# A change to a kernel

A Trainium2 kernel in raw Bass. Each change is traced through the code before it is run; then its result is given, and at the end why.

## The inputs

The reference program's inputs, by name, type and shape:

~~~text
x: float32 [64, 64, 128]
ctx_1024: float32 [64, 64, 128]
L0_attn_Wq: float32 [128, 64]
L0_attn_Wk: float32 [128, 16]
L0_attn_Wv: float32 [128, 32]
L0_attn_Wp: float32 [128, 128]
L0_attn_bp: float32 [128]
L0_xattn_igate_kernel: float32 [384, 8]
L0_xattn_igate_bias: float32 [8]
L0_xattn_fgate_kernel: float32 [384, 8]
L0_xattn_fgate_bias: float32 [8]
L0_xattn_outnorm_weight: float32 [8, 16]
L0_ffn_ternary_weight: int32 [128, 128]
L0_ffn_bias: float32 [128]
L0_ffn_act_scale: float32 []
L1_attn_Wqkv_w: float32 [384, 128]
L1_attn_Wqkv_b: float32 [384]
L1_attn_out_w: float32 [128, 128]
L1_attn_out_b: float32 [128]
L1_xattn_w_q: float32 [128, 128]
L1_xattn_b_q: float32 [128]
L1_xattn_w_k: float32 [128, 128]
L1_xattn_b_k: float32 [128]
L1_xattn_w_v: float32 [128, 128]
L1_xattn_b_v: float32 [128]
L1_xattn_w_o: float32 [128, 128]
L1_xattn_b_o: float32 [128]
L1_ffn_Wg: float32 [8, 128]
L1_ffn_W1: float32 [8, 341, 128]
L1_ffn_W2: float32 [8, 341, 128]
L1_ffn_W3: float32 [8, 128, 341]
~~~

## The kernel

This version passes the check below. Parts that the changes do not touch are left out, as marked.

~~~python
from contextlib import ExitStack
import concourse.bass as bass
from concourse import mybir
ALU = mybir.AluOpType
ACT = mybir.ActivationFunctionType
AX = mybir.AxisListType
F32 = mybir.dt.float32
BF16 = mybir.dt.bfloat16
U32 = mybir.dt.uint32
P = 128
SEQ = 64
TPC = 4
CW = TPC * P
NCH = 8
NT = NCH * TPC
# ... lines 16 to 26 left out
W_Q, W_CQ, W_K, W_CK, W_V, W_BV, W_O, W_BO, W_N = 0, 256, 512, 768, 896, 1024, 1152, 1408, 1536
# ... lines 28 to 35 left out
class Chain:
    def __init__(self, eng, sem):
        self.eng, self.sem, self.base, self.n = eng, sem, 0, 0
    def at(self, base):
        self.base, self.n = base, 0
    def link(self, ins):
        ins.then_inc(self.sem, 1)
        self.n += 1
        self.eng.wait_ge(self.sem, self.base + self.n)
def over_chunks(eng, chain, lens, prologue, body, epilogue=None):
    first, each = lens
    if chain:
        chain.at(0)
    prologue()
    body(0, 0, True)
    if chain:
        assert chain.n == first, (chain.n, first)
    with eng.Fori(0, (NCH - 2) // 2) as it:
        for u in range(2):
            if chain:
                chain.at(it * (2 * each) + (u * each + first))
            body(it * 2 + (1 + u), (1 + u) % 2, True)
            if chain:
                assert chain.n == each, (chain.n, each)
    if chain:
        chain.at((NCH - 2) * each + first)
    body(NCH - 1, (NCH - 1) % 2, False)
    if epilogue:
        epilogue()
def behind(c, u, i, lag, steps, what):
    k = i - lag
    if k >= 0:
# ... lines 68 to 73 stand in the diff
NP_ = len(MP)
MSLOT = {(0, 1): "x", (1, 0): "pre", (2, 0): "cum", (2, 1): "a", (3, 0): "v", (3, 1): "m"}
class Attn:
    def __init__(self, name, reps, scale, mask, kv_ctx, first):
        self.name, self.reps, self.scale, self.mask, self.kv_ctx, self.first = name, reps, scale, mask, kv_ctx, first
        self.steps = reps * TPC
        self.on_dve = ("k0", "k1", "v", "q0", "q1") if first else ("v",) if reps > 1 else ("v", "q1")
        self.phases = ["x"] + (["ctx"] if first else []) + ["k0", "k1", "v", "q0", "q1"]
        if reps > 1:
            self.slots = {(0, 1): "x", (1, 0): "k0", (2, 1): "out", (3, 0): "k1", (4, 0): "v", (5, 0): "q0", (6, 0): "q1"}
        else:
            self.slots = {(0, 1): "x", (1, 0): "k0", (1, 1): "k1", (2, 0): "v", (2, 1): "out", (3, 0): "q0", (3, 1): "q1"}
            if first:
                self.slots.update({(0, 0): "x", (0, 1): "ctx"})
        def order(prev, more):
            uses = []
            for i in range(self.steps):
                for at in (0, 1):
                    ph = self.slots.get((i, at))
                    if ph == "out" and prev or ph not in (None, "out") and more:
                        uses.append(ph)
            return uses
        self.orders = {"first": order(False, True), "mid": order(True, True), "last": order(True, False)}
    def base(self, c):
        n = len(self.phases)
# ... lines 99 to 101 left out
    def use(self, c, key):
        kind = "first" if is_first(c) else "last" if isinstance(c, int) and c == NCH - 1 else "mid"
        return self.base(c) + self.orders[kind].index(key)
    def prep(self, c, phase):
        if is_first(c):
            return self.phases.index(phase)
        return self.use(c - 1, phase)
    def tail(self):
        return self.base(NCH - 1) + len(self.orders["last"])
def decoder(nc, x_in, ctx_in, c32, c16, attn_w, ml_w, ffn_w, ffn_t, ffn_s, moe_g, moe_w1, moe_w2, moe_w3, out):
# ... lines 112 to 114 left out
    with ExitStack() as stack:
# ... lines 116 to 121 left out
        wts = [sb(f"wts{i}", [P, W_N]) for i in range(3)]
# ... lines 123 to 149 left out
        rstd = sb("rstd", [P, NT])
# ... lines 151 to 154 left out
        psX = stack.enter_context(nc.psum_tensor("psX", [P, CW], F32))
# ... lines 156 to 190 left out
        ctx_st = [vm[:, i, :, :, :].rearrange("p t j k -> p (t j k)")[:, 0:CW] for i in range(2)]
# ... lines 192 to 199 left out
        stages = [Attn("a0", 1, 0.5, 1, False, True),
                  Attn("a1", 3, 8 ** -0.5, 0, False, False),
                  Attn("a2", 1, 8 ** -0.5, None, True, False)]
        S = {}
        for st in stages:
            S[st.name] = {k: sem(f"{st.name}_{k}") for k in (
                "x_in0", "x_in1", "staged", "x_norm", "x_kept", "mix_full", "mix_free", "k_spread0", "k_spread1", "score", "shifted", "prob",
                "recip", "scaled", "turned", "turned_out", "ctx_full", "ctx_done", "stat", "rstd", "dve")}
        M = {k: sem(f"m_{k}") for k in (
            "x_norm", "x_kept", "mix_full", "mix_free", "k_spread0", "k_spread1", "gate_abs", "gate_exp", "gate_ln", "gate_lf",
            "score", "decay", "prod", "turned", "turned_out", "ctx_full", "ctx_done", "nm", "enm", "a_up", "cum_up",
            "pool", "summed", "stat", "rstd", "dve", "var")}
        F = {k: sem(f"f_{k}") for k in (
            "x_norm", "x_kept", "x_turned", "quant", "out", "taken", "stat", "rstd", "dve")}
        G = {k: sem(f"g_{k}") for k in (
            "x_norm", "x_kept", "x_turned", "x_up", "logit", "logit_up", "shift", "exp", "w_in", "h1", "sil", "h2", "hid",
            "out", "taken", "var", "rstd", "dve", "normed", "stored", "fin")}
# ... lines 217 to 220 left out
        def _(sp):
            for dst, src in ((cst, c32), (wts[0], attn_w[0]), (cmask, c16)):
                sp.dma_start(dst[:, :], src).then_inc(w_first, 16)
            raw = [vm[:, i, :, :, :].rearrange("p t j k -> p (t j k)")[:, 0:CW].rearrange("p (n d) -> p n d", n=TPC)
                   for i in range(2)]
            def keys(st, c, u):
                s = S[st.name]
                need(sp, s["score"], c * (2 * st.steps) - 2 * st.steps)
                sp.wait_ge(s["mix_free"], st.prep(c, "k1") + 1)
                for hh in range(8):
                    rows = slice(16 * hh, 16 * hh + 16)
                    sp.dma_start(kbd[u][rows, :, hh, :], kd[rows, u, :, :]).then_inc(s[f"k_spread{u}"], 16)
            def load(st, c, u):
                s = S[st.name]
                if not (isinstance(c, int) and c < 2):
                    sp.wait_ge(s["mix_full"], st.prep(c - 2, "ctx") + 1)
                    sp.wait_ge(s["x_kept"], c * 2 - 2)
                sp.dma_start(xs[:, u, :].rearrange("p (n d) -> p n d", n=TPC),
                             x_t[:, bass.ts(c, TPC), :]).then_inc(s[f"x_in{u}"], 16)
                sp.dma_start(raw[u], ctx_t[:, bass.ts(c, TPC), :]).then_inc(s[f"x_in{u}"], 16)
            st = stages[0]
            load(st, 0, 0)
            load(st, 1, 1)
            for dst, src in ((wts[1], attn_w[1]), (wts[2], attn_w[2]), (mlw, ml_w), (ffw, ffn_w), (fft, ffn_t), (mog, moe_g), (w3, moe_w3)):
                sp.dma_start(dst[:, :], src).then_inc(w_in, 16)
            sp.dma_start(scl[:, 0:1], ffn_s).then_inc(w_in, 16)
            sp.wait_ge(zeroed, ZEROED)
            keys(st, 0, 0)
            load(st, 2, 0)
            keys(st, 1, 1)
            load(st, 3, 1)
            keys(st, 2, 0)
            with sp.Fori(0, (NCH - 4) // 2) as it:
                for u in range(2):
                    load(st, it * 2 + (4 + u), u)
                    keys(st, it * 2 + (3 + u), 1 - u)
            keys(st, NCH - 1, 1)
            sp.wait_ge(S["a0"]["score"], 2 * stages[0].steps * NCH)
            def ml_keys(c, u):
                need(sp, M["score"], (c - 1) * TPC)
                for h in range(8):
                    rows = slice(16 * h, 16 * h + 16)
                    sp.dma_start(kbd[u][rows, 0, h, :], ctxT[rows, bass.ts(c, CW)]).then_inc(M[f"k_spread{u}"], 16)
# ... lines 264 to 272 stand in the diff
            sp.dma_start(w2v, moe_w2).then_inc(G["w_in"], 16)
            def store(c):
                sp.wait_ge(G["normed"], c + 1)
                sp.dma_start(out_t[:, bass.ts(c, TPC), :],
                             xres[:, bass.ts(c, TPC), :]).then_inc(G["stored"], 16)
            with sp.Fori(0, NCH) as c:
                store(c)
            sp.wait_ge(G["stored"], 16 * NCH)
        @block.gpsimd
        def _(g):
# ... lines 283 to 285 left out
            def rstd_of(c, stat, done):
                g.wait_ge(stat, c + 1)
                g.tensor_tensor(rstd[:, bass.ts(c, TPC)], mv[:, bass.ts(c, TPC), 1], cst[:, C_HALF:C_HALF + TPC],
                                ALU.pow).then_inc(done, 1)
            def keep(c, u, s, bias):
                g.wait_ge(s["x_norm"], c + 1)
                dst = xres[:, bass.ts(c, TPC), :]
                src = xs[:, u, :].rearrange("p (n d) -> p n d", n=TPC)
                if bias is None:
                    g.tensor_copy(dst, src).then_inc(s["x_kept"], 1)
                else:
                    g.tensor_tensor(dst, src, spread(bias.unsqueeze(1), [P, TPC, P]), ALU.add).then_inc(s["x_kept"], 1)
            def stage(c, u, dst, free, done):
                if free is not None:
                    g.wait_ge(*free)
                g.tensor_copy(dst[u], ctxT[:, bass.ts(c, CW)]).then_inc(done, 1)
            def later_operands():
                g.wait_ge(w_in, N_W)
                for i in (1, 2):
                    g.tensor_scalar(wts[i][:, W_K:W_V], wts[i][:, W_K:W_V], stages[i].scale, None, ALU.mult).then_inc(scaled, 1)
                g.tensor_tensor(mlw[:, 16:32], mlw[:, 16:32], mlw[:, 32:48], ALU.add).then_inc(scaled, 1)
                g.tensor_scalar(fftf[:, :], fft[:, :], -1.0, None, ALU.add).then_inc(tern_f, 1)
                g.wait_ge(S["a0"]["mix_full"], stages[0].prep(NCH - 1, "ctx") + 1)
                g.memset(vm[:, :, :, :, :], 0.0).then_inc(M["cum_up"], 1)
                g.wait_ge(M["cum_up"], 1)
# ... lines 311 to 326 stand in the diff
                                    spread(bias.unsqueeze(1), [P, TPC, P]), ALU.add).then_inc(s["x_kept"], 2)
                def divide(n, i):
                    g.wait_ge(s["recip"], n + 1)
                    for h in range(HALVES):
                        p = prob[i % 2][:, h * CW:(h + 1) * CW].rearrange("p (a k) -> p a k", a=8)
                        g.tensor_tensor(p, p, spread(recip[i % 2][:, 8 * h:8 * h + 8].unsqueeze(2), [P, 8, SEQ]),
                                        ALU.mult).then_inc(s["scaled"], 1)
                def body(c, u, more):
                    for i in range(st.steps):
                        behind(c, u, i, 1, st.steps, lambda n, uu, k: divide(n, k))
                        if i == 0 and more:
                            if st.first:
                                keep_first(c + 1, 1 - u)
                            else:
                                if st.kv_ctx:
                                    stage(c + 1, 1 - u, ctx_st, None if is_first(c) else (s["mix_full"], st.base(c)), s["staged"])
                                keep(c + 1, 1 - u, s, bias)
                        if i == 3 and not is_first(c):
                            rstd_of(c - 1, s["stat"], s["rstd"])
                    if st.first and not more:
# ... lines 347 to 352 stand in the diff
            chain = Chain(g, M["pool"])
            def ml_finish(c, u):
# ... lines 355 to 360 left out
                g.wait_ge(M["x_kept"], c + 1)
                g.tensor_tensor(xres[:, bass.ts(c, TPC), :], h3, xres[:, bass.ts(c, TPC), :], ALU.add).then_inc(M["summed"], 1)
                rstd_of(c, M["stat"], M["rstd"])
            def ml_body(c, u, more):
                if more:
                    stage(c + 1, 1 - u, kvst, None if is_first(c) else (M["mix_full"], (c + 1) * NP_), M["a_up"])
                    keep(c + 1, 1 - u, M, None)
                if not is_first(c):
                    ml_finish(c - 1, 1 - u)
            g.wait_ge(S["a0"]["mix_free"], stages[0].prep(NCH - 1, "ctx") + 1)
            for u in range(2):
                g.wait_ge(S["a0"][f"k_spread{u}"], 128 * NCH // 2)
            over_chunks(g, chain, (0, 3), lambda: [stage(0, 0, kvst, None, M["a_up"]), keep(0, 0, M, None)],
                        ml_body, lambda: ml_finish(NCH - 1, 1))
            def ff_body(c, u, more):
                if more:
# ... lines 377 to 385 stand in the diff
        @block.tensor
        def _(pe):
# ... lines 388 to 392 left out
            def values(src, wv):
                for t in range(TPC):
                    for h2 in range(2):
                        for b in range(2):
                            o = t * P + b * SEQ
# ... lines 398 to 404 stand in the diff
                    if ph == "x":
                        if st.first:
                            pe.wait_ge(s[f"x_in{u}"], of_parity(c, u, 32))
                        else:
                            pe.wait_ge(s["x_norm"], c + 1)
                        mm = turn_chunk(u, xs[:, u, :])
                    elif ph == "ctx":
                        mm = turn_chunk(u, ctx_st[u])
                    elif ph[0] in "kq":
                        if st.first and ph[0] == "k" and is_first(c):
                            pe.wait_ge(w_scaled, 1)
                        w = (W_K if ph[0] == "k" else W_Q) + P * int(ph[1])
                        src = ctxT[:, bass.ts(c, CW)] if st.kv_ctx and ph[0] == "k" else xT[:, u, :]
                        mm = pe.matmul(psX[:, :], wt[:, w:w + P], src, start=True, stop=True)
                    else:
                        if st.kv_ctx:
# ... lines 421 to 426 stand in the diff
                    if not (is_first(c) and i < 2):
                        pe.wait_ge(s["prob"], n - 1)
# ... lines 429 to 439 left out
                    for h in range(HALVES):
                        if i == 0:
                            pe.wait_ge(s["mix_free"], st.prep(c, f"q{h}") + 1)
# ... lines 443 to 447 left out
                        mm.then_inc(s["score"], 1)
# ... lines 449 to 455 left out
                def mix(n, u, i, c=None):
                    if i == 0:
                        pe.wait_ge(s["mix_free"], st.prep(c, "v") + 1)
# ... lines 459 to 467 left out
                def project(u, steps, use):
                    need(pe, s["mix_free"], use)
                    pe.wait_ge(s["ctx_done"], steps)
                    for t in range(TPC):
                        for h in range(HALVES):
                            mm = pe.matmul(psX[:, t * P:(t + 1) * P], q[:, u, h, t * P:(t + 1) * P],
                                           wt[:, W_O + h * P:W_O + (h + 1) * P], start=h == 0, stop=h == 1)
                    mm.then_inc(s["mix_full"], 1)
                def slot(c, u, i, at, more):
                    ph = st.slots.get((i, at))
                    if ph == "out" and not is_first(c):
                        project(1 - u, c * st.steps, st.use(c, "out"))
                    elif ph not in (None, "out") and more:
                        prepare(c + 1, 1 - u, ph)
                def body(c, u, more):
                    for i in range(st.steps):
                        score(c, u, i)
                        behind(c, u, i, 3, st.steps, lambda n, uu, k: mix(n, uu, k, c))
                        slot(c, u, i, 0, more)
                        behind(c, u, i, 2, st.steps, lambda n, uu, k: turn(n, k))
# ... lines 488 to 499 stand in the diff
                need(pe, M["mix_free"], n)
                if ph == "x":
                    pe.wait_ge(M["x_norm"], c + 1)
                    mm = turn_chunk(u, xs[:, u, :])
                elif ph == "v":
                    mm = values(kvst[u], cst[:, C_PV:C_PV + P])
                elif ph == "pre":
                    pe.wait_ge(M["a_up"], c + 1)
                    for t in range(TPC):
                        o = psX[:, t * 16:(t + 1) * 16]
                        pe.matmul(o, xT[:, u, t * P:(t + 1) * P], mlw[:, 0:16], start=True, stop=False)
                        mm = pe.matmul(o, kvst[u][:, t * P:(t + 1) * P], mlw[:, 16:32], start=False, stop=True)
                elif ph == "cum":
                    pe.wait_ge(M["gate_lf"], c + 1)
                    mm = pe.matmul(psX[:, 0:32], cst[:, C_CUM:C_CUM + P], lf.rearrange("p t g -> p (t g)"), start=True, stop=True)
                elif ph == "a":
                    mm = pe.transpose(psX[0:32, 0:P], agate, ident)
                else:
                    mm = pe.transpose(psX[:, 0:P], gT[:, P:2 * P], ident)
                mm.then_inc(M["mix_full"], 1)
            def ml_score(c, u, t):
# ... lines 521 to 523 left out
                if t == 0:
                    pe.wait_ge(M["mix_free"], (c + 1) * NP_ - 2)
# ... lines 526 to 540 left out
                if t == 0:
                    pe.wait_ge(M["mix_free"], (c + 1) * NP_)
                mm = pe.matmul(dec, ident, spread(negM[u][:, t, :].unsqueeze(2), [P, 8, SEQ]), start=False, stop=True,
                          skip_group_check=True)
                mm.then_inc(M["score"], 1)
# ... lines 546 to 558 left out
            def ml_body(c, u, more):
                for i in range(TPC):
                    ml_score(c, u, i)
                    behind(c, u, i, 1, TPC, lambda n, uu, k: ml_turn(n, k))
                    if more and (i, 0) in MSLOT:
                        ml_prepare(c + 1, 1 - u, MSLOT[i, 0])
                    behind(c, u, i, 2, TPC, ml_mix)
                    if more and (i, 1) in MSLOT:
                        ml_prepare(c + 1, 1 - u, MSLOT[i, 1])
# ... lines 568 to 573 left out
            over_chunks(pe, None, (0, 0), lambda: [ml_prepare(0, 0, ph) for ph in MP], ml_body, ml_epilogue)
            pe.wait_ge(tern_f, 1)
            pe.wait_ge(M["mix_free"], NCH * NP_)
            pe.transpose(psX[:, 0:P], fftf[:, :], ident).then_inc(tern_T, 1)
            def ff_turn(c, u):
                pe.wait_ge(F["x_norm"], c + 1)
                if not (isinstance(c, int) and c < 2):
                    pe.wait_ge(F["quant"], c - 1)
                for t in range(TPC):
                    mm = pe.transpose(psS[u][:, t * P:(t + 1) * P], xs[:, u, t * P:(t + 1) * P], ident)
                mm.then_inc(F["x_turned"], 1)
            def ff_body(c, u, more):
                pe.wait_ge(F["quant"], c + 1)
                need(pe, F["taken"], c)
                for t in range(TPC):
                    mm = pe.matmul(psV[:, t * P:(t + 1) * P], xT[:, u, t * P:(t + 1) * P], ffT[:, :], start=True, stop=True)
                mm.then_inc(F["out"], 1)
# ... lines 591 to 598 stand in the diff
                    pe.wait_ge(G["x_up"], (c - 1) * 2)
                for t in range(TPC):
                    mm = pe.transpose(psS[u][:, t * P:(t + 1) * P], xs[:, u, t * P:(t + 1) * P], ident)
                mm.then_inc(G["x_turned"], 1)
            def g_body(c, u, more):
                pe.wait_ge(G["x_up"], c * 2 + 1)
                need(pe, G["logit_up"], c)
                for t in range(TPC):
                    mm = pe.matmul(psX[:, t * NEXP:(t + 1) * NEXP], xT[:, u, t * P:(t + 1) * P], mog[:, :], start=True, stop=True)
                mm.then_inc(G["logit"], 1)
                if more:
                    g_turn(c + 1, 1 - u)
            over_chunks(pe, None, (0, 0), lambda: g_turn(0, 0), g_body)
            NU = NEXP * 3
            pe.wait_ge(G["w_in"], 32)
            pe.wait_ge(G["x_up"], 2 * NCH)
            def hidden(c, k, first):
                e, p = divmod(k, 3)
                n = c * NU + k
# ... lines 618 to 643 left out
            expert_chunk(0, True)
            with pe.Fori(1, NCH) as c:
                expert_chunk(c, False)
# ... lines 647 to 653 stand in the diff
                        return
                    act.wait_ge(s["mix_full"], st.prep(c, ph) + 1)
                    if ph == "x":
                        ins = act.copy(xT[:, u, :], psX[:, :])
                    elif ph == "ctx":
                        ins = act.copy(ctxT[:, bass.ts(c, CW)], psX[:, :])
                    elif ph[0] == "k":
                        h = int(ph[1])
                        if h == 0 and not (isinstance(c, int) and c < 2):
                            act.wait_ge(s[f"k_spread{u}"], of_parity(c - 2, u, 128))
                        o = W_CK + h * SEQ
                        ins = act.activation(kd[:, u, h, :], psX[:, :], ACT.Identity, bias=wt[:, o:o + 1])
                    else:
                        h = int(ph[1])
                        for b in range(2):
                            o = W_CQ + (h * 2 + b) * SEQ
                            ins = act.activation(
                                q[:, u, h, :].rearrange("p (t b k) -> p t b k", t=TPC, b=2)[:, :, b, :],
# ... lines 672 to 677 stand in the diff
                    if not (is_first(c) and i < 2):
                        act.wait_ge(s["turned"], n - 1)
                    act.activation(prob[i % 2], psS[i % 2][:, :], ACT.Exp).then_inc(s["prob"], 1)
# ... lines 681 to 694 left out
                def slot(c, u, i, at, more):
                    ph = st.slots.get((i, at))
                    if more and ph not in (None, "out"):
                        prepare(c + 1, 1 - u, ph)
                def body(c, u, more):
                    for i in range(st.steps):
                        behind(c, u, i, 3, st.steps, context)
                        slot(c, u, i, 0, more)
                        behind(c, u, i, 2, st.steps, lambda n, uu, k: turned(n, k, is_first(c) and k < 2))
                        exps(c, i)
# ... lines 705 to 715 stand in the diff
                n = c * NP_ + MP.index(ph)
                if ph == "x":
                    act.wait_ge(M["mix_full"], n + 1)
                    act.copy(xT[:, u, :], psX[:, :]).then_inc(M["mix_free"], 1)
                elif ph == "pre":
                    act.wait_ge(M["gate_abs"], c + 1)
                    act.activation(flog, fabs, ACT.Exp).then_inc(M["gate_exp"], 1)
                    act.wait_ge(M["gate_exp"], c + 1)
                    act.activation(flog, flog, ACT.Ln, bias=1.0).then_inc(M["gate_ln"], 1)
                elif ph == "m":
                    act.wait_ge(M["nm"], c + 1)
                    act.activation(enm[u], enm[u], ACT.Exp).then_inc(M["enm"], TPC)
# ... lines 728 to 732 left out
            def ml_decay(c, t):
                n = c * TPC + t
                act.wait_ge(M["score"], n + 1)
# ... lines 736 to 738 left out
            def ml_body(c, u, more):
                for i in range(TPC):
                    ml_decay(c, i)
                    behind(c, u, i, 1, TPC, lambda n, uu, k: ml_turned(n, k, is_first(c) and k < 2))
                    for ph in (("x",), ("pre",), (), ("m",))[i]:
                        if more:
# ... lines 745 to 752 stand in the diff
                act.copy(ctxT[:, bass.ts(c, CW)], psS[u][:, 0:CW]).then_inc(G["x_up"], 1)
            g_body(0, 0)
            with act.Fori(0, 3) as it:
                for u in range(2):
                    g_body(it * 2 + (1 + u), (1 + u) % 2)
            g_body(NCH - 1, 1)
# ... lines 759 to 773 left out
        def _(dve):
            dve.memset(kbd[0][:, :, :, :], 0.0).then_inc(zeroed, 1)
            dve.wait_ge(w_first, 48)
            dve.tensor_scalar(wts[0][:, W_K:W_V], wts[0][:, W_K:W_V], stages[0].scale, None, ALU.mult).then_inc(w_scaled, 1)
            dve.wait_ge(zeroed, ZEROED)
            def normalise(c, u, s, prev):
                dve.wait_ge(prev, c + 1)
                if not (isinstance(c, int) and c < 2):
                    dve.wait_ge(s["x_kept"], c - 1)
                for t in range(TPC):
                    n = c * TPC + t
                    ins = dve.tensor_scalar(xs[:, u, t * P:(t + 1) * P], xres[:, n, :], mv[:, n, 0:1],
                                            rstd[:, bass.ts(n, 1)], ALU.subtract, ALU.mult)
                ins.then_inc(s["x_norm"], 1)
# ... lines 788 to 798 left out
            def values_out(u, wv, s):
                src = psX[:, :].rearrange("p (t b j d) -> p t b j d", t=TPC, b=2, j=8)
                for h2 in range(2):
                    rows = slice(h2 * SEQ, (h2 + 1) * SEQ)
                    for b in range(2):
                        o = h2 * 16 + b * 8
                        bv = wv[rows, h2 * SEQ:(h2 + 1) * SEQ].rearrange("p (j d) -> p j d", j=8)
# ... lines 806 to 814 stand in the diff
                    if ph not in st.on_dve:
                        return
                    dve.wait_ge(s["mix_full"], st.prep(c, ph) + 1)
                    if ph[0] == "k":
                        h = int(ph[1])
                        if h == 0 and not (isinstance(c, int) and c < 2):
                            dve.wait_ge(s[f"k_spread{u}"], of_parity(c - 2, u, 128))
                        ck = wt[:, W_CK + h * SEQ:W_CK + (h + 1) * SEQ]
                        dve.tensor_tensor(kd[:, u, h, :].rearrange("p (b k) -> p b k", b=8),
                                          psX[:, :].rearrange("p (b k) -> p b k", b=8),
                                          spread(ck.unsqueeze(1), [P, 8, SEQ]), ALU.add).then_inc(s["mix_free"], 1)
                    elif ph[0] == "q":
                        h = int(ph[1])
                        for b in range(2):
                            o = W_CQ + (h * 2 + b) * SEQ
                            cq = wt[:, o:o + SEQ]
                            ins = dve.scalar_tensor_tensor(
                                q[:, u, h, :].rearrange("p (t b k) -> p t b k", t=TPC, b=2)[:, :, b, :],
                                psX[:, :].rearrange("p (t b k) -> p t b k", t=TPC, b=2)[:, :, b, :],
                                cst[:, C_MB + b:C_MB + b + 1], spread(cq.unsqueeze(1), [P, TPC, SEQ]), ALU.mult, ALU.add)
# ... lines 835 to 840 stand in the diff
                        dve.wait_ge(s["score"], c * (2 * st.steps) + (2 * i + h + 1))
                        ins = dve.tensor_reduce(rmax[i % 2][:, 8 * h:8 * h + 8], sc[:, 8 * h:8 * h + 8, :], AX.X, ALU.max)
# ... lines 843 to 849 left out
                def residual(c, use):
                    dve.wait_ge(s["x_kept"], c * 2 + 2 if st.first else c + 1)
                    dve.wait_ge(s["mix_full"], use + 1)
                    dve.tensor_tensor(xres[:, bass.ts(c, TPC), :], psX[:, :].rearrange("p (n d) -> p n d", n=TPC),
                                      xres[:, bass.ts(c, TPC), :], ALU.add).then_inc(s["mix_free"], 1)
                    dve.wait_ge(s["mix_free"], use + 1)
                    moments(chain, c, s["stat"])
                def slot(c, u, i, at, more):
# ... lines 858 to 860 left out
                    elif ph not in (None, "out") and more:
                        prepare(c + 1, 1 - u, ph)
                def body(c, u, more):
                    for i in range(st.steps):
                        if i == 0 and more:
                            prepare(c + 1, 1 - u, "norm")
                        shift(c, i)
                        slot(c, u, i, 0, more)
# ... lines 869 to 878 stand in the diff
                n = c * NP_ + MP.index(ph) if ph in MP else None
                if ph == "norm":
                    normalise(c, u, M, S["a0"]["rstd"])
# ... lines 882 to 884 left out
                if ph in ("norm", "lf", "x"):
                    return
                dve.wait_ge(M["mix_full"], n + 1)
                if ph == "v":
# ... lines 889 to 894 left out
                    ins.then_inc(M["mix_free"], 1)
                elif ph == "pre":
                    dve.tensor_tensor(pre, psX[:, 0:64].rearrange("p (t g) -> p t g", t=TPC),
                                      spread(mlw[:, 48:64].unsqueeze(1), [P, TPC, 16]), ALU.add).then_inc(M["mix_free"], 1)
                    dve.wait_ge(M["mix_free"], n + 1)
                    dve.scalar_tensor_tensor(fabs, pre[:, :, 8:16], -1.0, pre[:, :, 8:16], ALU.mult, ALU.min).then_inc(M["gate_abs"], 1)
                elif ph == "cum":
                    chain.link(dve.tensor_copy(cum, psX[:, 0:32]))
                    dve.tensor_tensor(agate.rearrange("p (t g) -> p t g", t=TPC), pre[:, :, 0:8],
                                      cum.rearrange("p (t g) -> p t g", t=TPC), ALU.subtract).then_inc(M["mix_free"], 1)
                elif ph == "a":
# ... lines 906 to 909 left out
                    dve.tensor_tensor(abd[0:32, u, :, :, :], spread(a4, [32, 2, 8, SEQ]), spread(d4, [32, 2, 8, SEQ]),
                                      ALU.mult).then_inc(M["mix_free"], 1)
                else:
                    dve.tensor_scalar(negM[u], psX[:, 0:32].rearrange("p (t g) -> p t g", t=TPC), -1.0, None,
                                      ALU.mult).then_inc(M["mix_free"], 1)
                    dve.wait_ge(M["mix_free"], n + 1)
# ... lines 916 to 946 left out
            def ml_moments(c):
                dve.wait_ge(M["summed"], c + 1)
# ... lines 949 to 960 stand in the diff
                        ml_prepare(c + 1, 1 - u, MSLOT[i, 1])
                    behind(c, u, i, 2, TPC, ml_ctx)
                    if more and i < 3 and (i, 1) in MSLOT:
                        ml_prepare(c + 1, 1 - u, MSLOT[i, 1])
                    if more and i == 1:
                        ml_prepare(c + 1, 1 - u, "lf")
# ... lines 967 to 970 left out
            def ff_weights():
                dve.wait_ge(w_in, N_W)
                scale, finite = Chain(dve, scl_done), scl[:, 3:4]
# ... lines 974 to 990 left out
            over_chunks(dve, chain, (3 + 3 + 8, 3 + 16 + 5 + 2),
                        lambda: [ml_prepare(0, 0, ph) for ph in ("norm", "x", "pre", "lf", "cum", "a", "v", "m")],
                        ml_body, ml_epilogue)
            chain = Chain(dve, F["dve"])
            def ff_quantise(c, u):
                dve.wait_ge(F["x_turned"], c + 1)
                qn = tmp[:, u, :]
                chain.link(dve.tensor_scalar(qn, psS[u][:, 0:CW], scl[:, 2:3], ROUND, ALU.mult, ALU.add))
                chain.link(dve.tensor_scalar(qn, qn, -ROUND, 127.0, ALU.add, ALU.min))
                dve.tensor_scalar(xT[:, u, :], qn, -127.0, scl[:, 1:2], ALU.max, ALU.mult).then_inc(F["quant"], 1)
# ... lines 1001 to 1006 stand in the diff
                                  xres[:, bass.ts(c, TPC), :], ALU.add).then_inc(F["taken"], 1)
                dve.wait_ge(F["taken"], c + 1)
                moments(chain, c, F["stat"])
# ... lines 1010 to 1018 stand in the diff
                    dve.wait_ge(G["x_turned"], c - 1)
                    dve.wait_ge(G["x_kept"], c - 1)
                for t in range(TPC):
                    n = c * TPC + t
# ... lines 1023 to 1028 stand in the diff
            def g_body(c, u, more):
                if more:
                    g_norm(c + 1, 1 - u)
# ... lines 1032 to 1038 stand in the diff
            dve.tensor_tensor(gate[:, :, :], gl, each(gm), ALU.subtract).then_inc(G["shift"], 1)
            chain.link(dve.tensor_tensor(g1, g1, iota, ALU.mult))
            chain.link(dve.tensor_reduce(gn, g1, AX.X, ALU.max))
# ... lines 1042 to 1055 left out
            fin = Chain(dve, G["fin"])
            def take(c, e, first):
                dve.wait_ge(G["out"], c * NEXP + e + 1)
                if first and e == 0:
                    dve.wait_ge(G["x_kept"], NCH)
# ... lines 1061 to 1071 left out
            def out_norm(c):
                dve.wait_ge(G["rstd"], c + 1)
                for t in range(TPC):
                    n = c * TPC + t
                    ins = dve.tensor_scalar(xres[:, n, :], xres[:, n, :], mv[:, n, 0:1], rstd[:, bass.ts(n, 1)],
# ... lines 1077 to 1102 left out
def kernel(**inputs):
# ... lines 1104 to 1114 left out
    def blob(wq, bq, wk, bk, wv, bv, wo, bo):
# ... lines 1116 to 1127 left out
        b[:, W_BO:W_BO + P] = np.broadcast_to(bo, (P, P))
# ... lines 1129 to 1200 left out
~~~

## The check

Each version is built for the chip and then run in the instruction-level simulator with its race detector on. The run must end, and the outputs must be finite and agree with the reference within bounds. A version can fail by a data race, a semaphore race, a deadlock, NaN or inf, wrong values, a read of memory that it has not written, or a refusal by the build. The simulator fills memory that was never written with NaN and refuses most reads of bytes that still belong to an earlier tile.

## Change 1, to the kernel above

~~~diff
--- before.py
+++ after.py
@@ -68,6 +68,10 @@
         what(c * steps + k, u, k)
     elif not is_first(c):
         what(c * steps + k, 1 - u, k + steps)
+def before_next(prepare, *phases):
+    if prepare:
+        for ph in phases:
+            prepare(0, 0, ph)
 def is_first(c):
     return isinstance(c, int) and c == 0
 MP = ["x", "pre", "cum", "a", "v", "m"]
@@ -264,9 +268,11 @@
             sp.wait_ge(S["a0"]["mix_free"], stages[0].prep(NCH - 1, "ctx") + 1)
             over_chunks(sp, None, (0, 0), lambda: ml_keys(0, 0),
                         lambda c, u, more: ml_keys(c + 1, 1 - u) if more else None)
-            for st, before, n in ((stages[1], M["score"], NCH * TPC), (stages[2], S["a1"]["score"], 2 * stages[1].steps * NCH)):
-                sp.wait_ge(before, n)
-                over_chunks(sp, None, (0, 0), lambda: keys(st, 0, 0),
+            for st, before, n in ((stages[1], M["score"], TPC), (stages[2], S["a1"]["score"], 2 * stages[1].steps)):
+                sp.wait_ge(before, n * (NCH - 1))
+                keys(st, 0, 0)
+                sp.wait_ge(before, n * NCH)
+                over_chunks(sp, None, (0, 0), lambda: None,
                             lambda c, u, more: keys(st, c + 1, 1 - u) if more else None)
             sp.wait_ge(S["a2"]["score"], 2 * stages[2].steps * NCH)
             sp.dma_start(w1v, moe_w1).then_inc(G["w_in"], 16)
@@ -311,16 +317,16 @@
                 for h2 in range(2):
                     g.memset(vm[h2 * SEQ:(h2 + 1) * SEQ, :, :, :, 64 + h2], 1.0).then_inc(M["cum_up"], 1)
                 g.wait_ge(M["cum_up"], 3)
-            def attention(st, wt):
+            def attn_start(st, wt):
+                if st.kv_ctx:
+                    stage(0, 0, ctx_st, None, S[st.name]["staged"])
+                keep(0, 0, S[st.name], wt[:, W_BO:W_BO + P])
+            def attention(st, wt, start_next=None):
                 s = S[st.name]
                 bias = wt[:, W_BO:W_BO + P]
                 def prologue():
                     if st.first:
                         keep_first(0, 0)
-                    else:
-                        if st.kv_ctx:
-                            stage(0, 0, ctx_st, None, s["staged"])
-                        keep(0, 0, s, bias)
                 def keep_first(c, u):
                     g.wait_ge(s[f"x_in{u}"], of_parity(c, u, 32))
                     g.tensor_tensor(xres[:, bass.ts(c, TPC), :], xs[:, u, :].rearrange("p (n d) -> p n d", n=TPC),
@@ -347,6 +353,8 @@
                         later_operands()
                 def epilogue():
                     divide(NCH * st.steps - 1, st.steps - 1)
+                    if start_next:
+                        start_next()
                     rstd_of(NCH - 1, s["stat"], s["rstd"])
                 over_chunks(g, None, (0, 0), prologue, body, epilogue)
             attention(stages[0], wts[0])
@@ -377,9 +385,10 @@
                     keep(c + 1, 1 - u, F, ffw[:, 0:P])
                 rstd_of(c, F["stat"], F["rstd"])
             over_chunks(g, None, (0, 0), lambda: keep(0, 0, F, ffw[:, 0:P]), ff_body)
-            attention(stages[1], wts[1])
-            attention(stages[2], wts[2])
-            over_chunks(g, None, (0, 0), lambda: keep(0, 0, G, None),
+            attn_start(stages[1], wts[1])
+            attention(stages[1], wts[1], lambda: attn_start(stages[2], wts[2]))
+            attention(stages[2], wts[2], lambda: keep(0, 0, G, None))
+            over_chunks(g, None, (0, 0), lambda: None,
                         lambda c, u, more: keep(c + 1, 1 - u, G, None) if more else None)
             with g.Fori(0, NCH) as c:
                 rstd_of(c, G["var"], G["rstd"])
@@ -398,7 +407,7 @@
                             mm = pe.matmul(psX[h2 * SEQ:(h2 + 1) * SEQ, o:o + SEQ], src[:, o:o + SEQ],
                                            wv[:, h2 * SEQ:(h2 + 1) * SEQ], start=True, stop=True)
                 return mm
-            def attention(st, wt):
+            def preparer(st, wt):
                 s = S[st.name]
                 def prepare(c, u, ph):
                     need(pe, s["mix_free"], st.prep(c, ph))
@@ -421,6 +430,10 @@
                             pe.wait_ge(s["staged"], c + 1)
                         mm = values(ctx_st[u] if st.kv_ctx else xT[:, u, :], wt[:, W_V:W_V + P])
                     mm.then_inc(s["mix_full"], 1)
+                return prepare
+            def attention(st, wt, begun=False, nxt=None):
+                s, prepare = S[st.name], preparer(st, wt)
+                ready = preparer(nxt, wts[stages.index(nxt)]) if nxt else None
                 def score(c, u, i):
                     n = c * st.steps + i
                     r, t = divmod(i, TPC)
@@ -488,12 +501,22 @@
                         slot(c, u, i, 1, more)
                 def epilogue():
                     u, n = (NCH - 1) % 2, NCH * st.steps
+                    if nxt:
+                        pe.wait_ge(s["mix_free"], st.tail())
+                    before_next(ready, "x")
                     mix(n - 3, u, st.steps - 3)
+                    before_next(ready, "k0")
                     for d in (2, 1):
                         turn(n - d, st.steps - d)
                         mix(n - d, u, st.steps - d)
+                        before_next(ready, "k1" if d == 2 else "v")
+                    if nxt:
+                        pe.wait_ge(S[nxt.name]["mix_free"], 4)
                     project(u, n, st.tail())
-                over_chunks(pe, None, (0, 0), lambda: [prepare(0, 0, ph) for ph in st.phases], body, epilogue)
+                    if nxt:
+                        pe.wait_ge(s["mix_free"], st.tail() + 1)
+                    before_next(ready, "q0", "q1")
+                over_chunks(pe, None, (0, 0), lambda: [prepare(0, 0, ph) for ph in st.phases if not begun], body, epilogue)
             attention(stages[0], wts[0])
             def ml_prepare(c, u, ph):
                 n = c * NP_ + MP.index(ph)
@@ -591,8 +614,8 @@
                 if more:
                     ff_turn(c + 1, 1 - u)
             over_chunks(pe, None, (0, 0), lambda: ff_turn(0, 0), ff_body)
-            attention(stages[1], wts[1])
-            attention(stages[2], wts[2])
+            attention(stages[1], wts[1], nxt=stages[2])
+            attention(stages[2], wts[2], begun=True)
             def g_turn(c, u):
                 pe.wait_ge(G["x_norm"], c + 1)
                 if not (isinstance(c, int) and c < 2):
@@ -647,7 +670,7 @@
             down(NCH - 1, NEXP - 1, False)
         @block.scalar
         def _(act):
-            def attention(st, wt):
+            def preparer(st, wt):
                 s = S[st.name]
                 def prepare(c, u, ph):
                     if ph in st.on_dve:
@@ -672,6 +695,10 @@
                                 psX[:, :].rearrange("p (t b k) -> p t b k", t=TPC, b=2)[:, :, b, :],
                                 ACT.Identity, bias=wt[:, o:o + 1], scale=cst[:, C_MB + b:C_MB + b + 1])
                     ins.then_inc(s["mix_free"], 1)
+                return prepare
+            def attention(st, wt, begun=False, nxt=None):
+                s, prepare = S[st.name], preparer(st, wt)
+                ready = preparer(nxt, wts[stages.index(nxt)]) if nxt else None
                 def exps(c, i):
                     n = c * st.steps + i
                     act.wait_ge(s["shifted"], n + 1)
@@ -705,11 +732,15 @@
                         slot(c, u, i, 1, more)
                 def epilogue():
                     u, n = (NCH - 1) % 2, NCH * st.steps
+                    before_next(ready, "x")
                     context(n - 3, u, st.steps - 3)
+                    before_next(ready, "k0")
                     for d in (2, 1):
                         turned(n - d, st.steps - d, False)
                         context(n - d, u, st.steps - d)
-                over_chunks(act, None, (0, 0), lambda: [prepare(0, 0, ph) for ph in st.phases], body, epilogue)
+                        before_next(ready, "k1" if d == 2 else "v")
+                    before_next(ready, "q0", "q1")
+                over_chunks(act, None, (0, 0), lambda: [prepare(0, 0, ph) for ph in st.phases if not begun], body, epilogue)
             act.wait_ge(zeroed, ZEROED)
             attention(stages[0], wts[0])
             def ml_prepare(c, u, ph):
@@ -745,8 +776,8 @@
                             ml_prepare(c + 1, 1 - u, ph)
             over_chunks(act, None, (0, 0), lambda: [ml_prepare(0, 0, ph) for ph in MP], ml_body,
                         lambda: ml_turned(NCH * TPC - 1, 3, False))
-            attention(stages[1], wts[1])
-            attention(stages[2], wts[2])
+            attention(stages[1], wts[1], nxt=stages[2])
+            attention(stages[2], wts[2], begun=True)
             def g_body(c, u):
                 act.wait_ge(G["x_turned"], c + 1)
                 act.copy(xT[:, u, :], psS[u][:, 0:CW]).then_inc(G["x_up"], 1)
@@ -806,9 +837,8 @@
                         ins = dve.tensor_tensor(vbd[rows, u, :, :, o:o + 8], src[rows, :, b, :, :],
                                                 spread(bv.unsqueeze(1), [SEQ, TPC, 8, DH]), ALU.add)
                 ins.then_inc(s["mix_free"], 1)
-            def attention(st, wt, prev):
+            def preparer(st, wt, prev):
                 s = S[st.name]
-                chain = Chain(dve, s["dve"])
                 def prepare(c, u, ph):
                     if ph == "norm" and not st.first:
                         normalise(c, u, s, prev)
@@ -835,6 +865,10 @@
                         ins.then_inc(s["mix_free"], 1)
                     else:
                         values_out(u, wt[:, W_BV:W_BV + P], s)
+                return prepare
+            def attention(st, wt, prev, begun=(), nxt=None, norm_next=None):
+                s, prepare = S[st.name], preparer(st, wt, prev)
+                chain = Chain(dve, s["dve"])
                 def shift(c, i):
                     sc = psS[i % 2][:, :].rearrange("p (h k) -> p h k", h=16)
                     for h in range(HALVES):
@@ -869,10 +903,14 @@
                         behind(c, u, i, 1, st.steps, lambda n, uu, k: total(n, k))
                         slot(c, u, i, 1, more)
                 def epilogue():
+                    if norm_next:
+                        norm_next()
                     total(NCH * st.steps - 1, st.steps - 1)
+                    before_next(nxt, "v")
                     residual(NCH - 1, st.tail())
+                    before_next(nxt, "q1")
                 over_chunks(dve, chain, (2 * st.steps - 1, 2 * st.steps + 2),
-                            lambda: [prepare(0, 0, ph) for ph in ["norm"] + st.phases], body, epilogue)
+                            lambda: [prepare(0, 0, ph) for ph in ["norm"] + st.phases if ph not in begun], body, epilogue)
             attention(stages[0], wts[0], None)
             chain = Chain(dve, M["dve"])
             def ml_prepare(c, u, ph):
@@ -949,12 +987,12 @@
                 moments(chain, c, M["stat"])
             def ml_body(c, u, more):
                 for i in range(TPC):
-                    if more and i == 0:
-                        ml_prepare(c + 1, 1 - u, "norm")
                     n = c * TPC + i
                     dve.wait_ge(M["decay"], n + 1)
                     dve.scalar_tensor_tensor(prob[i % 2][:, 0:CW], psS[i % 2][:, 0:CW], 0.25, prob[i % 2][:, 0:CW],
                                              ALU.mult, ALU.mult).then_inc(M["prod"], 1)
+                    if more and i == 0:
+                        ml_prepare(c + 1, 1 - u, "norm")
                     if more and (i, 0) in MSLOT:
                         ml_prepare(c + 1, 1 - u, MSLOT[i, 0])
                     if more and i == 3:
@@ -1001,6 +1039,9 @@
             def ff_body(c, u, more):
                 if more:
                     normalise(c + 1, 1 - u, F, M["rstd"])
+                else:
+                    dve.wait_ge(F["x_kept"], NCH - 1)
+                    normalise(0, 0, S["a1"], F["rstd"])
                 dve.wait_ge(F["x_kept"], c + 1)
                 dve.wait_ge(F["out"], c + 1)
                 dve.tensor_tensor(xres[:, bass.ts(c, TPC), :], psV[:, :].rearrange("p (n d) -> p n d", n=TPC),
@@ -1010,9 +1051,6 @@
                 if more:
                     ff_quantise(c + 1, 1 - u)
             over_chunks(dve, chain, (2 + 2 + 2, 2 + 2), lambda: [normalise(0, 0, F, M["rstd"]), ff_quantise(0, 0)], ff_body)
-            attention(stages[1], wts[1], F["rstd"])
-            attention(stages[2], wts[2], S["a1"]["rstd"])
-            chain = Chain(dve, G["dve"])
             def g_norm(c, u):
                 dve.wait_ge(S["a2"]["rstd"], c + 1)
                 if not (isinstance(c, int) and c < 2):
@@ -1023,6 +1061,10 @@
                     ins = dve.tensor_scalar(xs[:, u, t * P:(t + 1) * P], xres[:, n, :], mv[:, n, 0:1],
                                             rstd[:, bass.ts(n, 1)], ALU.subtract, ALU.mult)
                 ins.then_inc(G["x_norm"], 1)
+            cross = preparer(stages[2], wts[2], S["a1"]["rstd"])
+            attention(stages[1], wts[1], F["rstd"], begun=("norm",), nxt=cross, norm_next=lambda: cross(0, 0, "norm"))
+            attention(stages[2], wts[2], S["a1"]["rstd"], begun=["norm"] + stages[2].phases, norm_next=lambda: g_norm(0, 0))
+            chain = Chain(dve, G["dve"])
             iota = spread(cst[:, C_IOTA:C_IOTA + 8].unsqueeze(1), [P, NT, NEXP])
             def each(a):
                 return spread(a.unsqueeze(2), [P, NT, NEXP])
@@ -1032,7 +1074,7 @@
                 dve.wait_ge(G["logit"], c + 1)
                 dve.tensor_copy(gl[:, bass.ts(c, TPC), :], psX[:, 0:32].rearrange("p (t g) -> p t g", t=TPC))\
                    .then_inc(G["logit_up"], 1)
-            over_chunks(dve, None, (0, 0), lambda: g_norm(0, 0), g_body)
+            over_chunks(dve, None, (0, 0), lambda: None, g_body)
             dve.wait_ge(G["logit_up"], NCH)
             chain.link(dve.tensor_reduce(gm, gl, AX.X, ALU.max))
             chain.link(dve.tensor_tensor(g1, gl, each(gm), ALU.is_equal))
~~~

### Trace

1. The diff, hunk by hunk.
 - `before_next` helper: calls `prepare(0, 0, ph)` when a preparer is given.
 - SP: chunk-0 `keys` of a1 and a2 (kbd[0], kd[:,0]) wait for 7 chunks of scores instead of 8.
 - Pool: `attn_start` split out; `start_next` runs after the last `divide` (ctx_st[0], xres chunk 0, x_kept, staged). F→a1, a1→a2 and a2→G use it.
 - PE: `preparer`; the a1 epilogue interleaves a2 phases x,k0,k1,v,q0,q1 (psX, mix_full, mix_free). a2 has `begun=True`, no `nxt`.
 - ACT: the same interleaving (xT, kd, q).
 - DVE: `preparer`, `norm_next`; v and q1 of a2 inside a1's epilogue (vbd, q, xs[:,0]).
 - DVE `ml_body`: norm moved behind the first product.
 - DVE `ff_body`: the last trip normalises a1 chunk 0. `g_norm(0, 0)` moves into a2's epilogue; G's prologue becomes empty.

2. SP waits. a1 has 12 steps, 24 scores a chunk; 24*7 = 168 means chunks 0 to 6 are scored. Chunk 6 is the last user of kbd[0]; chunk 7 uses kbd[1]. For M, 4*7 = 28 gives the same. `keys(st, 0, 0)` also waits for `mix_free` of k1 (index 2, so 3), after which kd[:,0] is full. After that `sp.wait_ge(before, n * NCH)` protects kbd[1]. This closes.

3. F→a1 on DVE. At c=7, `dve.wait_ge(F["x_kept"], NCH - 1)` waits for 7, so Pool has read xs[:,0] of chunk 6. PE's read of it is covered by `F["x_turned"]` ≥ 7, waited for in `ff_quantise(6)`. `F["rstd"]` ≥ 1 comes from Pool's trip 0. The a1 prologue skips "norm", so x_norm counts once. `normalise` links nothing, so the chain counts hold. PE's first a1 psX write follows the F matmuls, which needed ffT already drained from psX.

4. `ml_body`. Could norm behind `M["decay"]` deadlock? At chunk c, decay (c,0) needs score (c,0), which PE issues before its "x" at slot (0,1). Pool's keep(c+1) waits for x_norm, and DVE waits for `summed` only at i=3. No cycle appears.

5. a1→a2, slots and order. PE waits `s["mix_free"]` ≥ `st.tail()`, so every earlier psX use has drained. Then x (a2 mix_full 1), k0 (2, needs free 1), k1 (3), v (4). ACT drains x,k0,k1 (free 1,2,3) and DVE drains v (free 4). `pe.wait_ge(S[nxt.name]["mix_free"], 4)` precedes `project`; `pe.wait_ge(s["mix_free"], st.tail() + 1)` precedes q0 and q1. psX therefore has one owner at a time.

6. Deadlock in that epilogue? PE "x" needs a2 x_norm 1. DVE runs `norm_next()` first, needing only a1 rstd ≥ 1, long met. Then `total` feeds recip, Pool divides, PE turns and mixes, and v follows. DVE's v waits for mix_full 4, which depends on no later DVE work. DVE `residual` waits for `project`, which needs v free: already given. Then q1 is last on both. No cycle.

7. Buffers there. xs[:,0]: Pool's a1 keep(6) is covered by `residual(6)`, which waits for x_kept ≥ 7 in body 7. vbd[:,0] and q[:,0] belong to chunk 6, whose mixes and projection PE issued before the a2 phases; PE matmuls complete in program order according to the Trainium skill's TensorE page, so the later mix_full covers them. kd[:,0] was read by a1's chunk-6 spread DMAs; the PE wait for k_spread sits in left-out lines, and nothing printed contradicts it. Pool's ctx_st[0] copy uses vm, with no printed use in a1. xres chunk 0 is rewritten by keep only after x_norm 1, which follows DVE's read. These close, except for what the left-out lines hold.

8. a2→G, DVE side. The epilogue is now `norm_next()` = `g_norm(0, 0)`, then `total`, then `residual(NCH - 1, st.tail())`. g_norm needs a2 rstd ≥ 1, writes xs[:,0], and raises `G["x_norm"]` to 1. xs[:,0] is free, since residual(6) waited for a2 x_kept ≥ 7. Pool's `keep(0, 0, G, None)` follows x_norm; xres chunk 0 is untouched by residual(7), which uses tiles 28 to 31.

9. a2→G, PE side. Before the change x_norm 1 came after DVE's `residual(7)`, which includes `dve.wait_ge(s["mix_free"], use + 1)`. Any PE work behind x_norm 1 was thereby behind the last psX read. Is there a replacement? In a2's epilogue `nxt` is None, so both `if nxt:` waits vanish. `project(u, n, st.tail())` needs only mix_free ≥ tail, writes psX[:, 0:512] and raises mix_full to tail+1.

10. Following PE onward: `g_turn(0, 0)` waits for x_norm ≥ 1, already met, and transposes into psS[0]. ACT, after its own epilogue, waits for x_turned ≥ 1, copies to xT[:,0] and raises `G["x_up"]` to 1. PE `g_body(0)` then waits for `G["x_up"]` ≥ 0*2+1 = 1; `need(pe, G["logit_up"], c)` with c = 0 asks for nothing. It issues `pe.matmul(psX[:, t * NEXP:(t + 1) * NEXP], ...)`, columns 0 to 31 of psX.

11. Meanwhile DVE's residual(7) reads `psX[:, :]` after mix_full ≥ tail+1. Does anything order this read before the matmul of step 10? x_norm 1 is raised before it on DVE. x_turned and x_up come from PE and ACT. ACT's last a2 work is `context(n-1)`, which precedes project and so cannot depend on residual. Waits between project and this matmul are all printed: x_norm, x_up, and an empty need. None involves the a2 mix_free tail+1.

12. So project's result can be overwritten, and PE's write and DVE's read of one bank have no order. The PSUM page of the Trainium skill says a TensorE write and a VectorE read on the same bank and quadrant at once raise PSUM_COLLISION. `logit_up` only guards chunks from 1 on. The psS[0] write itself is safe: the last mix follows turn, scaled, recip and prob, which consumed the scores.

13. Could timing hide it? The transposes and ACT's copy take time while DVE reads 512 columns, so values may come out right, yet the missing order exists on every schedule and the detector looks for order.

14. Weighing: the SP, F→a1, a1→a2 and M edits close in the printed lines. The single fault met is the first router matmul against a2's last residual read of psX, caused by moving g_norm(0,0) ahead of residual. A data race is forecast; wrong values would only be its consequence.

Verdict before the run: it fails with a data race (chance of passing: 6 in 100).

### Result

The version failed with a data race.

~~~text
PsumBankConflict: PSUM bank conflict (core 0): PE WRITE(psX) and the earlier DVE READ(psX) both use PSUM bank 7, partitions 0-31, and nothing orders them: the earlier instruction is DVE instruction #2011 and engine PE is only synchronized with DVE instructions through #2010.
Prior Instruction I-10864 : DVE TensorTensor wait:S[a2_mix_full]>=56 out=[dt.float32@xres_set+3584:[[4096, 128], [1, 512]]] in=[dt.float32@psX_set:[[512, 128], [1, 512]], dt.float32@xres_set+3584:[[4096, 128], [1, 512]]] op=AluOpType.add  update:S[a2_mix_free]++1
Current Instruction I-5408 :  PE Matmult wait:S[g_x_up]>=1 out=[dt.float32@psX_set:[[512, 128], [1, 8]]] in=[dt.float32@mog_set:[[8, 128], [1, 8]], dt.float32@xT_set:[[1024, 128], [1, 128]]] start_tensor_calc=True stop_tensor_calc=True tile_size=(128, 128) tile_position=(0, 0) 
~~~

## Trying a fix

Steps 9 to 12 found this. DVE #2011, waiting for a2_mix_full>=56, is `residual(7)`; PE's matmul, waiting for g_x_up>=1, is the first router matmul. PE needs a2 mix_free 56, `stages[2].tail() + 1`; waiting after `g_turn(0, 0)` keeps the early transposes.

~~~diff
--- before.py
+++ after.py
@@ -632,5 +632,5 @@
                 if more:
                     g_turn(c + 1, 1 - u)
-            over_chunks(pe, None, (0, 0), lambda: g_turn(0, 0), g_body)
+            over_chunks(pe, None, (0, 0), lambda: [g_turn(0, 0), pe.wait_ge(S["a2"]["mix_free"], stages[2].tail() + 1)], g_body)
             NU = NEXP * 3
             pe.wait_ge(G["w_in"], 32)
~~~

The tail is 6 + 6 + 42 + 1 = 55, so the residual's increment makes 56, the last on that semaphore, and no uncounted increment can follow. The residual needs only `project`, already issued, and Pool's earlier x_kept, so no cycle arises. The early transposes and Pool's copy remain ahead of it. A later fault in the router or expert part, hidden by this stop, is the remaining risk; it looks small. Chance of passing: 88 in 100.

The patched version passed the check.

The run confirms that the wait for 56 removes the conflict and that nothing hidden behind it fails the check; the patched version was not run on a chip. It cures the fault without taking back an edit. No overlap that was legal is given up: `g_norm(0, 0)`, `g_turn(0, 0)` and Pool's early copy are not held by the wait. The sum for the tail takes the body of `base` from left-out lines; the message's wait for a2_mix_full>=56 confirms it, since the residual waits for `use + 1`. The change's other hunks were not tested singly.

## Why change 1 failed

The rule that decides the case is the one on the Trainium skill's PSUM page: a TensorE write and a VectorE read of one bank and quadrant must not coincide. A chip is exposed to PSUM_COLLISION where the two overlap, and to a residual that adds router logits in place of projected values where the write comes first; neither was tried on a chip.

In the first kernel `g_norm(0, 0)` ran after the whole a2 attention, so `G["x_norm"]` at 1 implied the residual's own `mix_free` wait.

The trace in hindsight. The forecast was right. Steps 9 to 11 decided it: the implied order lost with the move, the empty `need` at c = 0, and no wait on the last `mix_free`.

Step 1 is loose: after introducing `start_next` it says "F→a1, a1→a2 and a2→G use it". F→a1 calls `attn_start` directly, and only the other two pass a `start_next`. Step 9 miscounts: it says that both `if nxt:` waits vanish, but PE's epilogue has three, on a1's `mix_free` at `st.tail()`, on a2's `mix_free` at 4 and on a1's `mix_free` at `st.tail() + 1`. It also says that `project` needs only `mix_free`, though `project` waits for `ctx_done` as well. None of these changes the finding.

Step 3 (`ffT` drained), step 4 (`summed` only at i=3) and step 7 (the `k_spread` wait, and `vm` unused in a1) rest partly on left-out lines. Step 14 says that the SP, F→a1, a1→a2 and M edits close in the printed lines, which is too much for the last three. The patched version keeps all those edits and passes, which settles them for the simulator only.

To carry over. When a producer's first step is moved ahead of the previous stage's last read of a PSUM tile, list what its semaphore used to imply, and check that the next stage's first write to the same bank and quadrants is still ordered after the read, above all where a guard asks nothing for chunk 0.
